# A change to a kernel

A Trainium2 kernel in raw Bass. Each change is traced through the code before it is run; then its result is given, and at the end why.

## The inputs

The reference program's inputs, by name, type and shape:

~~~text
x: float32 [64, 64, 512]
cond_1024: float32 [64, 256]
L0_cond_W3: float32 [256, 512]
L0_cond_b3: float32 [512]
L0_cond_W2: float32 [512, 512]
L0_cond_b2: float32 [512]
L0_ffn_W_base: float32 [512, 512]
L0_ffn_b_base: float32 [512]
L0_ffn_A_s: float32 [512, 16]
L0_ffn_B_s: float32 [16, 512]
L0_ffn_A_r: float32 [6, 512, 16]
L0_ffn_B_r: float32 [6, 16, 512]
L0_ffn_W_router: float32 [512, 6]
L0_ffn_b_router: float32 [6]
~~~

## The kernel

This version passes the check below.

~~~python
import concourse.bass as bass
from concourse import mybir
from contextlib import ExitStack
def adaln_ffn(nc, x, cond, W3, b3, W2, b2, W_base, b_base, A_s, B_s, A_r, B_r, W_router, b_router, out):
    F32 = mybir.dt.float32
    F32R = mybir.dt.float32r
    ALU = mybir.AluOpType
    ACT = mybir.ActivationFunctionType
    AX = mybir.AxisListType
    P = 128
    B, N, D = x.shape
    Q = cond.shape[1]
    E, _, R = A_r.shape
    KC = D // P
    QC = Q // P
    TG = 512
    TT = TG // P
    BG = TG // N
    NG = B * N // TG
    ONE = E
    SH = 16
    RO = 32
    assert ONE < SH and SH + R <= RO and RO + E * R == P and TT == KC and NG % 2 == 0
    x_groups = x.rearrange("b n d -> (b n) d").rearrange("(g t p) d -> g p t d", t=TT, p=P)
    out_groups = out.rearrange("b n d -> (b n) d").rearrange("(g t p) d -> g p t d", t=TT, p=P)
    ctx = ExitStack()
    with ctx:
        def sb(name, shape, dt=F32):
            return ctx.enter_context(nc.sbuf_tensor(name, shape, dt))
        def bank(name):
            return ctx.enter_context(nc.psum_tensor(name, [P, 512], F32))
        def sem(name):
            return ctx.enter_context(nc.semaphore(name))
        x_nat = [sb(f"x_nat{i}", [P, TT, D]) for i in range(2)]
        out_nat = [sb(f"out_nat{i}", [P, TT, D]) for i in range(2)]
        vsum = [sb(f"vsum{i}", [P, BG]) for i in range(2)]
        x1_sum = [sb(f"x1_sum{i}", [P, TG]) for i in range(2)]
        x1_full = [sb(f"x1_full{i}", [P, TG]) for i in range(2)]
        x1_hi = [sb(f"x1_hi{i}", [P, KC, TG], F32R) for i in range(2)]
        x1_lo = [sb(f"x1_lo{i}", [P, KC, TG], F32R) for i in range(2)]
        y_full = [sb(f"y_full{i}", [P, TG]) for i in range(2)]
        y_hi = sb("y_hi", [P, KC, TG], F32R)
        y_lo = sb("y_lo", [P, KC, TG], F32R)
        h_sb = sb("h_sb", [P, TG])
        hw_full = sb("hw_full", [P, TG])
        hw_hi = sb("hw_hi", [P, TG], F32R)
        hw_lo = sb("hw_lo", [P, TG], F32R)
        W2_f = sb("W2_f", [P, KC, D])
        Wb_f = sb("Wb_f", [P, KC, D])
        Wd_f = sb("Wd_f", [P, KC, P])
        Wu_f = sb("Wu_f", [P, D])
        W2_hi = sb("W2_hi", [P, KC, D], F32R)
        W2_lo = sb("W2_lo", [P, KC, D], F32R)
        Wb_hi = sb("Wb_hi", [P, KC, D], F32R)
        Wb_lo = sb("Wb_lo", [P, KC, D], F32R)
        Wd_hi = sb("Wd_hi", [P, KC, P], F32R)
        Wd_lo = sb("Wd_lo", [P, KC, P], F32R)
        Wu_hi = sb("Wu_hi", [P, D], F32R)
        Wu_lo = sb("Wu_lo", [P, D], F32R)
        W3_sb = sb("W3_sb", [P, QC, D])
        cond_sb = sb("cond_sb", [B, Q])
        condT = sb("condT", [P, QC, B])
        qT = sb("qT", [P, KC, B])
        b3_sb = sb("b3_sb", [P, KC])
        b2_sb = sb("b2_sb", [P, KC])
        h_bias = sb("h_bias", [P, 1])
        ident = sb("ident", [P, P])
        earlier = sb("earlier", [P, E, E])
        lmax = sb("lmax", [P, TT])
        logit = sb("logit", [P, TT, E])
        diff = sb("diff", [P, TT, E, E])
        tie = sb("tie", [P, TT, E, E])
        beats = sb("beats", [P, TT, E, E])
        rank = sb("rank", [P, TT, E])
        expo = sb("expo", [P, TT, E])
        expo_top = sb("expo_top", [P, TT, E])
        den = sb("den", [P, TT])
        rden = sb("rden", [P, TT])
        w_nat = sb("w_nat", [P, TT, P])
        prod = [bank(f"prod{i}") for i in range(4)]
        xT = [bank(f"xT{i}") for i in range(2)]
        hT = bank("hT")
        gate_ps = bank("gate_ps")
        h_nat = gate_ps[:, :].rearrange("p (t r) -> p t r", r=P)
        gate_logits = h_nat[:, :, 0:E]
        x_loaded = [sem(f"x_loaded{i}") for i in range(2)]
        stored = [sem(f"stored{i}") for i in range(2)]
        cond_loaded, W3_loaded, b3_loaded, b2_loaded = sem("cond_loaded"), sem("W3_loaded"), sem("b3_loaded"), sem("b2_loaded")
        W2_loaded, Wb_loaded, Wd_loaded, Wu_loaded = sem("W2_loaded"), sem("Wb_loaded"), sem("Wd_loaded"), sem("Wu_loaded")
        bias_loaded = sem("bias_loaded")
        zeroed, ident_ready, const_ready = sem("zeroed"), sem("ident_ready"), sem("const_ready")
        bias_ready = sem("bias_ready")
        condT_done, condT_copied, q_done, qT_ready = sem("condT_done"), sem("condT_copied"), sem("q_done"), sem("qT_ready")
        W_hi_ready, W_lo_ready = sem("W_hi_ready"), sem("W_lo_ready")
        xT_done, vsum_ready, x1_sum_ready, x1_full_ready = sem("xT_done"), sem("vsum_ready"), sem("x1_sum_ready"), sem("x1_full_ready")
        x1_hi_ready, x1_lo_ready = sem("x1_hi_ready"), sem("x1_lo_ready")
        m1_done, y_full_ready, y_hi_ready, y_lo_ready = sem("m1_done"), sem("y_full_ready"), sem("y_hi_ready"), sem("y_lo_ready")
        h_done, h_ready = sem("h_done"), sem("h_ready")
        logits_done, logit_ready, expo_ready, gate_step = sem("logits_done"), sem("logit_ready"), sem("expo_ready"), sem("gate_step")
        w_ready, wT_done = sem("w_ready"), sem("wT_done")
        hw_ready, hw_hi_ready, hw_lo_ready = sem("hw_ready"), sem("hw_hi_ready"), sem("hw_lo_ready")
        m2_done, out_ready = sem("m2_done"), sem("out_ready")
        NW2, NWB = KC, 2 * KC
        NWD, NWU = 2 * KC + 1, 2 * KC + 2
        GATE_STEPS = 8
        block = ctx.enter_context(nc.Block())
        def per_batch(ap):
            return ap.rearrange("p (b n) -> p b n", n=N)
        def steps(eng, step):
            step(0, 0, first=True, last=False)
            with eng.Fori(0, (NG - 2) // 2) as pair:
                for half in range(2):
                    step(pair * 2 + (1 + half), (1 + half) % 2, first=False, last=False)
            step(NG - 1, (NG - 1) % 2, first=False, last=True)
        @block.sync
        def _(sp):
            sp.dma_start(cond_sb[:, :], cond).then_inc(cond_loaded, 16)
            sp.dma_start(W3_sb[:, :, :], W3.rearrange("(k p) d -> p k d", p=P)).then_inc(W3_loaded, 16)
            sp.dma_start(x_nat[0][:, :, :], x_groups[0]).then_inc(x_loaded[0], 16)
            sp.dma_start(W2_f[:, :, :], W2.rearrange("(k p) d -> p k d", p=P)).then_inc(W2_loaded, 16)
            sp.dma_start(x_nat[1][:, :, :], x_groups[1]).then_inc(x_loaded[1], 16)
            sp.dma_start(Wb_f[:, :, :], W_base.rearrange("(k p) d -> p k d", p=P)).then_inc(Wb_loaded, 16)
            def step(g, par, load):
                for t in range(TT):
                    sp.wait_ge(out_ready, TT * g + t + 1)
                    sp.dma_start(out_groups[g, :, t, :] if isinstance(g, int) else
                                 out_groups[bass.ds(g, 1), :, t, :].rearrange("a p d -> (a p) d"),
                                 out_nat[par][:, t, :]).then_inc(stored[par], 16)
                if load:
                    sp.dma_start(x_nat[par][:, :, :],
                                 x_groups[g + 2] if isinstance(g, int) else
                                 x_groups[bass.ds(g + 2, 1)].rearrange("a p t d -> (a p) t d")).then_inc(x_loaded[par], 16)
            step(0, 0, True)
            with sp.Fori(0, (NG - 4) // 2) as pair:
                for half in range(2):
                    step(pair * 2 + (1 + half), (1 + half) % 2, True)
            for g in range(NG - 3, NG):
                step(g, g % 2, g + 2 < NG)
            for par in range(2):
                sp.wait_ge(stored[par], 16 * TT * (NG // 2))
        @block.gpsimd
        def _(pool):
            nc.gpsimd.memset(ident[:, :], 0.0).then_inc(zeroed, 1)
            nc.gpsimd.memset(earlier[:, :, :], 1.0).then_inc(zeroed, 1)
            nc.gpsimd.memset(Wd_f[:, :, :], 0.0).then_inc(zeroed, 1)
            nc.gpsimd.memset(Wu_f[:, :], 0.0).then_inc(zeroed, 1)
            pool.wait_ge(zeroed, 2)
            nc.gpsimd.affine_select(out=ident[:, :], in_=ident[:, :], compare_op=ALU.not_equal, fill=1.0,
                                    base=0, pattern=[[-1, P]], channel_multiplier=1).then_inc(ident_ready, 1)
            nc.gpsimd.affine_select(out=earlier[:, :, :], in_=earlier[:, :, :], compare_op=ALU.is_gt, fill=0.0,
                                    base=0, pattern=[[1, E], [-1, E]], channel_multiplier=0).then_inc(const_ready, 1)
            nc.gpsimd.memset(w_nat[:, :, 0:RO], 0.0).then_inc(zeroed, 1)
            pool.wait_ge(zeroed, 5)
            nc.gpsimd.memset(w_nat[:, :, ONE:ONE + 1], 1.0).then_inc(const_ready, 1)
            nc.gpsimd.memset(w_nat[:, :, SH:SH + R], 1.0).then_inc(const_ready, 1)
            def scale(g, c):
                n = KC * g + c
                pool.wait_ge(x1_sum_ready, n + 1)
                if not (isinstance(g, int) and n < 2):
                    pool.wait_ge(x1_lo_ready, n - 1)
                nc.gpsimd.tensor_tensor(per_batch(x1_full[c % 2][:, :]), per_batch(x1_sum[c % 2][:, :]),
                                        qT[:, c, bass.ds(BG * g, BG)].unsqueeze(2).to_broadcast([P, BG, N]),
                                        ALU.mult).then_inc(x1_full_ready, 1)
            pool.wait_ge(qT_ready, KC)
            for c in range(KC):
                scale(0, c)
            for c in range(KC):
                scale(1, c)
            with pool.Fori(2, NG) as g:
                for c in range(KC):
                    scale(g, c)
        @block.scalar
        def _(act):
            act.dma_start(b3_sb[:, :], b3.rearrange("(k p) -> p k", p=P), allow_slow_non_contiguous=True).then_inc(b3_loaded, 16)
            act.dma_start(b2_sb[:, :], b2.rearrange("(k p) -> p k", p=P), allow_slow_non_contiguous=True).then_inc(b2_loaded, 16)
            act.wait_ge(zeroed, 4)
            act.dma_start(Wd_f[:, :, 0:E], W_router.rearrange("(k p) e -> p k e", p=P)).then_inc(Wd_loaded, 16)
            act.dma_start(Wd_f[:, :, SH:SH + R], A_s.rearrange("(k p) r -> p k r", p=P)).then_inc(Wd_loaded, 16)
            for e in range(E):
                act.dma_start(Wd_f[:, :, RO + R * e:RO + R * (e + 1)],
                              A_r[e].rearrange("(k p) r -> p k r", p=P)).then_inc(Wd_loaded, 16)
            act.dma_start(Wu_f[ONE:ONE + 1, :], b_base.rearrange("(a d) -> a d", a=1)).then_inc(Wu_loaded, 16)
            act.dma_start(Wu_f[SH:SH + R, :], B_s).then_inc(Wu_loaded, 16)
            act.dma_start(Wu_f[RO:P, :], B_r.rearrange("e r d -> (e r) d")).then_inc(Wu_loaded, 16)
            act.wait_ge(ident_ready, 1)
            nc.scalar.activation(h_bias[:, :], ident[:, ONE:ONE + 1], ACT.Copy).then_inc(bias_ready, 1)
            act.wait_ge(bias_ready, 1)
            act.dma_start(h_bias[0:E, :], b_router.rearrange("(e a) -> e a", a=1)).then_inc(bias_loaded, 16)
            act.wait_ge(condT_done, 1)
            nc.scalar.activation(condT[:, :, :], hT[:, 0:QC * B].rearrange("p (k b) -> p k b", b=B),
                                 ACT.Copy).then_inc(condT_copied, 1)
            act.wait_ge(b3_loaded, 16)
            act.wait_ge(q_done, 1)
            for c in range(KC):
                nc.scalar.activation(qT[:, c, :], gate_ps[:, c * B:(c + 1) * B], ACT.Relu,
                                     bias=b3_sb[:, c:c + 1]).then_inc(qT_ready, 1)
            def x1_split(g, par, c):
                act.wait_ge(x1_full_ready, KC * g + c + 1)
                nc.scalar.activation(x1_hi[par][:, c, :], x1_full[c % 2][:, :], ACT.Copy).then_inc(x1_hi_ready, 1)
            def relu(g, m, first):
                n = KC * g + m
                act.wait_ge(m1_done, n + 1)
                if not (first and m < 2):
                    act.wait_ge(y_lo_ready, n - 1)
                nc.scalar.activation(y_full[m % 2][:, :], prod[m][:, :], ACT.Relu,
                                     bias=b2_sb[:, m:m + 1]).then_inc(y_full_ready, 1)
                nc.scalar.activation(y_hi[:, m, :], prod[m][:, :], ACT.Relu,
                                     bias=b2_sb[:, m:m + 1]).then_inc(y_hi_ready, 1)
            act.wait_ge(W2_loaded, 16)
            for k in range(KC):
                nc.scalar.activation(W2_hi[:, k, :], W2_f[:, k, :], ACT.Copy).then_inc(W_hi_ready, 1)
            for c in range(KC):
                x1_split(0, 0, c)
            act.wait_ge(Wb_loaded, 16)
            for k in range(KC):
                nc.scalar.activation(Wb_hi[:, k, :], Wb_f[:, k, :], ACT.Copy).then_inc(W_hi_ready, 1)
            act.wait_ge(Wd_loaded, 16 * (2 + E))
            nc.scalar.activation(Wd_hi[:, :, :], Wd_f[:, :, :], ACT.Copy).then_inc(W_hi_ready, 1)
            act.wait_ge(Wu_loaded, 48)
            nc.scalar.activation(Wu_hi[:, :], Wu_f[:, :], ACT.Copy).then_inc(W_hi_ready, 1)
            act.wait_ge(b2_loaded, 16)
            act.wait_ge(bias_loaded, 16)
            def step(g, par, first, last):
                for m in range(KC):
                    relu(g, m, first)
                if not last:
                    x1_split(g + 1, 1 - par, 0)
                act.wait_ge(h_done, g + 1)
                if not first:
                    act.wait_ge(hw_ready, g)
                nc.scalar.activation(h_sb[:, :], hT[:, :], ACT.Identity, bias=h_bias[:, 0:1]).then_inc(h_ready, 1)
                if not last:
                    x1_split(g + 1, 1 - par, 1)
                act.wait_ge(logit_ready, g + 1)
                nc.scalar.activation(expo[:, :, :], logit[:, :, :], ACT.Exp).then_inc(expo_ready, 1)
                if not last:
                    x1_split(g + 1, 1 - par, 2)
                    x1_split(g + 1, 1 - par, 3)
                act.wait_ge(hw_ready, g + 1)
                nc.scalar.activation(hw_hi[:, :], hw_full[:, :], ACT.Copy).then_inc(hw_hi_ready, 1)
            steps(act, step)
        @block.vector
        def _(dve):
            def x1_sums(g, c, first=False):
                n = KC * g + c
                dve.wait_ge(xT_done, n + 1)
                nc.vector.tensor_reduce(vsum[c % 2][:, :], per_batch(xT[c % 2][:, :]), AX.X,
                                        ALU.add).then_inc(vsum_ready, 1)
                dve.wait_ge(vsum_ready, n + 1)
                if not (first and c < 2):
                    dve.wait_ge(x1_full_ready, n - 1)
                nc.vector.scalar_tensor_tensor(
                    out=per_batch(x1_sum[c % 2][:, :]), in0=per_batch(xT[c % 2][:, :]), scalar=float(N),
                    in1=vsum[c % 2][:, :].unsqueeze(2).to_broadcast([P, BG, N]),
                    op0=ALU.mult, op1=ALU.add).then_inc(x1_sum_ready, 1)
            def x1_rest(g, par, c):
                dve.wait_ge(x1_hi_ready, KC * g + c + 1)
                nc.vector.tensor_tensor(x1_lo[par][:, c, :], x1_full[c % 2][:, :],
                                        x1_hi[par][:, c, :].bitcast(F32), ALU.subtract).then_inc(x1_lo_ready, 1)
            def y_rest(g, m):
                dve.wait_ge(y_hi_ready, KC * g + m + 1)
                nc.vector.tensor_tensor(y_lo[:, m, :], y_full[m % 2][:, :],
                                        y_hi[:, m, :].bitcast(F32), ALU.subtract).then_inc(y_lo_ready, 1)
            def W_rest(lo, full, hi, n):
                dve.wait_ge(W_hi_ready, n)
                nc.vector.tensor_tensor(lo, full, hi.bitcast(F32), ALU.subtract).then_inc(W_lo_ready, 1)
            for c in range(KC):
                x1_sums(0, c, first=True)
                W_rest(W2_lo[:, c, :], W2_f[:, c, :], W2_hi[:, c, :], c + 1)
                x1_rest(0, 0, c)
            for k in range(KC):
                W_rest(Wb_lo[:, k, :], Wb_f[:, k, :], Wb_hi[:, k, :], NW2 + k + 1)
            W_rest(Wd_lo[:, :, :], Wd_f[:, :, :], Wd_hi[:, :, :], NWD)
            W_rest(Wu_lo[:, :], Wu_f[:, :], Wu_hi[:, :], NWU)
            dve.wait_ge(const_ready, 3)
            def rank_experts(g):
                done = GATE_STEPS * g
                dve.wait_ge(logits_done, g + 1)
                nc.vector.tensor_reduce(lmax[:, :], gate_logits, AX.X, ALU.max).then_inc(gate_step, 1)
                dve.wait_ge(gate_step, done + 1)
                nc.vector.tensor_tensor(logit[:, :, :], gate_logits,
                                        lmax[:, :].unsqueeze(2).to_broadcast([P, TT, E]),
                                        ALU.subtract).then_inc(logit_ready, 1)
                dve.wait_ge(logit_ready, g + 1)
                nc.vector.tensor_tensor(diff[:, :, :, :],
                                        logit[:, :, :].unsqueeze(2).to_broadcast([P, TT, E, E]),
                                        logit[:, :, :].unsqueeze(3).to_broadcast([P, TT, E, E]),
                                        ALU.subtract).then_inc(gate_step, 1)
                dve.wait_ge(gate_step, done + 2)
                flat = "p t e j -> p t (e j)"
                nc.vector.scalar_tensor_tensor(
                    out=tie[:, :, :, :].rearrange(flat), in0=diff[:, :, :, :].rearrange(flat), scalar=0.0,
                    in1=earlier[:, :, :].rearrange("p e j -> p (e j)").unsqueeze(1).to_broadcast([P, TT, E * E]),
                    op0=ALU.is_ge, op1=ALU.mult).then_inc(gate_step, 1)
                dve.wait_ge(gate_step, done + 3)
                nc.vector.scalar_tensor_tensor(
                    out=beats[:, :, :, :].rearrange(flat), in0=diff[:, :, :, :].rearrange(flat), scalar=0.0,
                    in1=tie[:, :, :, :].rearrange(flat), op0=ALU.is_gt, op1=ALU.max).then_inc(gate_step, 1)
                dve.wait_ge(gate_step, done + 4)
                nc.vector.tensor_reduce(rank[:, :, :], beats[:, :, :, :], AX.X, ALU.add).then_inc(gate_step, 1)
            def gates(g, first):
                done = GATE_STEPS * g
                dve.wait_ge(expo_ready, g + 1)
                nc.vector.tensor_reduce(den[:, :], expo[:, :, :], AX.X, ALU.add).then_inc(gate_step, 1)
                dve.wait_ge(gate_step, done + 6)
                nc.vector.scalar_tensor_tensor(out=expo_top[:, :, :], in0=rank[:, :, :], scalar=1.5,
                                               in1=expo[:, :, :], op0=ALU.is_lt, op1=ALU.mult).then_inc(gate_step, 1)
                nc.vector.reciprocal(rden[:, :], den[:, :]).then_inc(gate_step, 1)
                dve.wait_ge(gate_step, done + 8)
                if not first:
                    dve.wait_ge(wT_done, g)
                nc.vector.tensor_tensor(w_nat[:, :, RO:P].rearrange("p t (e r) -> p t e r", r=R),
                                        expo_top[:, :, :].unsqueeze(3).to_broadcast([P, TT, E, R]),
                                        rden[:, :].unsqueeze(2).unsqueeze(3).to_broadcast([P, TT, E, R]),
                                        ALU.mult).then_inc(w_ready, 1)
            def step(g, par, first, last):
                for m in range(3):
                    y_rest(g, m)
                if not last:
                    x1_sums(g + 1, 0)
                y_rest(g, 3)
                if not last:
                    x1_sums(g + 1, 1)
                    x1_rest(g + 1, 1 - par, 0)
                rank_experts(g)
                if not last:
                    x1_sums(g + 1, 2)
                    x1_rest(g + 1, 1 - par, 1)
                gates(g, first)
                if not last:
                    x1_sums(g + 1, 3)
                    x1_rest(g + 1, 1 - par, 2)
                    x1_rest(g + 1, 1 - par, 3)
                dve.wait_ge(wT_done, g + 1)
                if not first:
                    dve.wait_ge(hw_hi_ready, g)
                nc.vector.tensor_tensor(hw_full[:, :], h_sb[:, :], gate_ps[:, :], ALU.mult).then_inc(hw_ready, 1)
                dve.wait_ge(hw_hi_ready, g + 1)
                nc.vector.tensor_tensor(hw_lo[:, :], hw_full[:, :], hw_hi[:, :].bitcast(F32),
                                        ALU.subtract).then_inc(hw_lo_ready, 1)
                if not first:
                    if isinstance(g, int):
                        dve.wait_ge(stored[par], 16 * TT * (g // 2))
                    elif par == 0:
                        dve.wait_ge(stored[par], 8 * TT * g)
                    else:
                        dve.wait_ge(stored[par], 8 * TT * (g - 1))
                for t in range(TT):
                    dve.wait_ge(m2_done, TT * g + t + 1)
                    nc.vector.tensor_tensor(out_nat[par][:, t, :], prod[t][:, :], x_nat[par][:, t, :],
                                            ALU.add).then_inc(out_ready, 1)
            steps_dve = step
            steps_dve(0, 0, first=True, last=False)
            def later(eng):
                with eng.Fori(0, (NG - 4) // 2) as pair:
                    for half in range(2):
                        steps_dve(pair * 2 + (2 + half), half % 2, first=False, last=False)
            def step1():
                steps_dve(1, 1, first=False, last=False)
            step1()
            later(dve)
            for g in range(NG - 2, NG):
                steps_dve(g, g % 2, first=False, last=g == NG - 1)
        @block.tensor
        def _(pe):
            pe.wait_ge(ident_ready, 1)
            pe.wait_ge(cond_loaded, 16)
            for k in range(QC):
                last = nc.tensor.transpose(hT[:, k * B:(k + 1) * B], cond_sb[:, k * P:(k + 1) * P], ident[0:B, 0:B])
            last.then_inc(condT_done, 1)
            def transpose_x(g, par, c, first=False):
                if c == 0:
                    if isinstance(g, int):
                        pe.wait_ge(x_loaded[par], 16 * (g // 2 + 1))
                    elif par == 0:
                        pe.wait_ge(x_loaded[par], 8 * g + 16)
                    else:
                        pe.wait_ge(x_loaded[par], 8 * g + 8)
                if not (first and c < 2):
                    pe.wait_ge(x1_sum_ready, KC * g + c - 1)
                for t in range(TT):
                    mm = nc.tensor.transpose(xT[c % 2][:, t * P:(t + 1) * P],
                                             x_nat[par][:, t, c * P:(c + 1) * P], ident[:, :])
                mm.then_inc(xT_done, 1)
            def product(psum, terms, start, stop):
                for i, (lhsT, rhs) in enumerate(terms):
                    mm = nc.tensor.matmul(psum, lhsT, rhs, start=start and i == 0,
                                          stop=stop and i == len(terms) - 1)
                return mm
            def m1(g, par, m, first):
                cols = slice(m * P, (m + 1) * P)
                if not first:
                    pe.wait_ge(out_ready, TT * (g - 1) + m + 1)
                for k in range(KC):
                    if m == 0:
                        pe.wait_ge(x1_lo_ready, KC * g + k + 1)
                    if first:
                        pe.wait_ge(W_lo_ready, k + 1)
                    mm = product(prod[m][:, :], [(W2_hi[:, k, cols], x1_hi[par][:, k, :]),
                                                 (W2_hi[:, k, cols], x1_lo[par][:, k, :]),
                                                 (W2_lo[:, k, cols], x1_hi[par][:, k, :])], k == 0, k == KC - 1)
                mm.then_inc(m1_done, 1)
            def h(g, first):
                if first:
                    pe.wait_ge(W_lo_ready, NWU)
                else:
                    pe.wait_ge(h_ready, g)
                for k in range(KC):
                    pe.wait_ge(y_lo_ready, KC * g + k + 1)
                    mm = product(hT[:, :], [(Wd_hi[:, k, :], y_hi[:, k, :]),
                                            (Wd_hi[:, k, :], y_lo[:, k, :]),
                                            (Wd_lo[:, k, :], y_hi[:, k, :])], k == 0, k == KC - 1)
                mm.then_inc(h_done, 1)
            def m2(g, t):
                toks = slice(t * P, (t + 1) * P)
                for k in range(KC):
                    product(prod[t][:, :], [(y_hi[:, k, toks], Wb_hi[:, k, :]),
                                            (y_hi[:, k, toks], Wb_lo[:, k, :]),
                                            (y_lo[:, k, toks], Wb_hi[:, k, :])], k == 0, False)
            def up(t):
                toks = slice(t * P, (t + 1) * P)
                product(prod[t][:, :], [(hw_hi[:, toks], Wu_hi[:, :]),
                                        (hw_hi[:, toks], Wu_lo[:, :]),
                                        (hw_lo[:, toks], Wu_hi[:, :])], False, True).then_inc(m2_done, 1)
            pe.wait_ge(W3_loaded, 16)
            pe.wait_ge(condT_copied, 1)
            for c in range(KC):
                for k in range(QC):
                    last = nc.tensor.matmul(gate_ps[:, c * B:(c + 1) * B], W3_sb[:, k, c * P:(c + 1) * P],
                                            condT[:, k, :], start=(k == 0), stop=(k == QC - 1))
            last.then_inc(q_done, 1)
            for c in range(KC):
                transpose_x(0, 0, c, first=True)
            def step(g, par, first, last):
                for m in range(KC):
                    m1(g, par, m, first)
                    if not last and m >= 2:
                        transpose_x(g + 1, 1 - par, m - 2)
                h(g, first)
                m2(g, 0)
                pe.wait_ge(h_ready, g + 1)
                if not first:
                    pe.wait_ge(hw_ready, g)
                for t in range(TT):
                    mm = nc.tensor.transpose(h_nat[:, t, :], h_sb[:, t * P:(t + 1) * P], ident[:, :])
                mm.then_inc(logits_done, 1)
                if not last:
                    transpose_x(g + 1, 1 - par, 2)
                m2(g, 1)
                if not last:
                    transpose_x(g + 1, 1 - par, 3)
                m2(g, 2)
                pe.wait_ge(w_ready, g + 1)
                for t in range(TT):
                    mm = nc.tensor.transpose(gate_ps[:, t * P:(t + 1) * P], w_nat[:, t, :], ident[:, :])
                mm.then_inc(wT_done, 1)
                m2(g, 3)
                pe.wait_ge(hw_lo_ready, g + 1)
                for t in range(TT):
                    up(t)
            steps(pe, step)
_INS = ['x', 'cond_1024', 'L0_cond_W3', 'L0_cond_b3', 'L0_cond_W2', 'L0_cond_b2', 'L0_ffn_W_base', 'L0_ffn_b_base',
        'L0_ffn_A_s', 'L0_ffn_B_s', 'L0_ffn_A_r', 'L0_ffn_B_r', 'L0_ffn_W_router', 'L0_ffn_b_router']
_OUTS = [((64, 64, 512), 'float32')]
def kernel(**inputs):
    import numpy as _np
    import concourse.bacc as _bacc
    from concourse import mybir as _mybir
    from concourse.bass_utils import run_bass_kernel_spmd as _run
    nc = _bacc.Bacc("TRN2", target_bir_lowering=False, num_devices=1)
    arrays, args = {}, []
    for name in _INS:
        a = _np.ascontiguousarray(inputs[name])
        arrays[f"in_{name}_dram"] = a
        args.append(nc.dram_tensor(f"in_{name}_dram", a.shape, _mybir.dt.from_np(a.dtype), kind="ExternalInput").ap())
    for i, (shape, dtype) in enumerate(_OUTS):
        dt = _mybir.dt.from_np(_np.dtype(dtype))
        args.append(nc.dram_tensor(f"out_{i}_dram", shape, dt, kind="ExternalOutput").ap())
    adaln_ffn(nc, *args)
    r = _run(nc, [arrays], core_ids=[0])
    return r.results[0]["out_0_dram"]
~~~

## The check

Each version is built for the chip and then run in the instruction-level simulator with its race detector on. The run must end, and the outputs must be finite and agree with the reference within bounds. A version can fail by a data race, a semaphore race, a deadlock, NaN or inf, wrong values, a read of memory that it has not written, or a refusal by the build. The simulator fills memory that was never written with NaN and refuses most reads of bytes that still belong to an earlier tile.

## Change 1, to the kernel above

~~~diff
--- before.py
+++ after.py
@@ -17,11 +17,14 @@
     TT = TG // P
     BG = TG // N
     NG = B * N // TG
+    S = 32
+    NQ = P // S
     ONE = E
     SH = 16
     RO = 32
     assert ONE < SH and SH + R <= RO and RO + E * R == P and TT == KC and NG % 2 == 0
     x_groups = x.rearrange("b n d -> (b n) d").rearrange("(g t p) d -> g p t d", t=TT, p=P)
+    x_quarters = x.rearrange("b n d -> (b n) d").rearrange("(g b i) (q f) -> g q i b f", b=TG // S, i=S, q=NQ)
     out_groups = out.rearrange("b n d -> (b n) d").rearrange("(g t p) d -> g p t d", t=TT, p=P)
     ctx = ExitStack()
     with ctx:
@@ -32,6 +35,8 @@
         def sem(name):
             return ctx.enter_context(nc.semaphore(name))
         x_nat = [sb(f"x_nat{i}", [P, TT, D]) for i in range(2)]
+        x_quart = [sb(f"x_quart{i}", [P, TG // S, KC * S]) for i in range(2)]
+        xT = [sb(f"xT{i}", [P, TG]) for i in range(2)]
         out_nat = [sb(f"out_nat{i}", [P, TT, D]) for i in range(2)]
         vsum = [sb(f"vsum{i}", [P, BG]) for i in range(2)]
         x1_sum = [sb(f"x1_sum{i}", [P, TG]) for i in range(2)]
@@ -78,12 +83,13 @@
         rden = sb("rden", [P, TT])
         w_nat = sb("w_nat", [P, TT, P])
         prod = [bank(f"prod{i}") for i in range(4)]
-        xT = [bank(f"xT{i}") for i in range(2)]
         hT = bank("hT")
+        logit_ps = bank("logit_ps")
         gate_ps = bank("gate_ps")
-        h_nat = gate_ps[:, :].rearrange("p (t r) -> p t r", r=P)
+        h_nat = logit_ps[:, :].rearrange("p (t r) -> p t r", r=P)
         gate_logits = h_nat[:, :, 0:E]
         x_loaded = [sem(f"x_loaded{i}") for i in range(2)]
+        quart_loaded = [sem(f"quart_loaded{i}") for i in range(2)]
         stored = [sem(f"stored{i}") for i in range(2)]
         cond_loaded, W3_loaded, b3_loaded, b2_loaded = sem("cond_loaded"), sem("W3_loaded"), sem("b3_loaded"), sem("b2_loaded")
         W2_loaded, Wb_loaded, Wd_loaded, Wu_loaded = sem("W2_loaded"), sem("Wb_loaded"), sem("Wd_loaded"), sem("Wu_loaded")
@@ -92,7 +98,7 @@
         bias_ready = sem("bias_ready")
         condT_done, condT_copied, q_done, qT_ready = sem("condT_done"), sem("condT_copied"), sem("q_done"), sem("qT_ready")
         W_hi_ready, W_lo_ready = sem("W_hi_ready"), sem("W_lo_ready")
-        xT_done, vsum_ready, x1_sum_ready, x1_full_ready = sem("xT_done"), sem("vsum_ready"), sem("x1_sum_ready"), sem("x1_full_ready")
+        xT_ready, vsum_ready, x1_sum_ready, x1_full_ready = sem("xT_ready"), sem("vsum_ready"), sem("x1_sum_ready"), sem("x1_full_ready")
         x1_hi_ready, x1_lo_ready = sem("x1_hi_ready"), sem("x1_lo_ready")
         m1_done, y_full_ready, y_hi_ready, y_lo_ready = sem("m1_done"), sem("y_full_ready"), sem("y_hi_ready"), sem("y_lo_ready")
         h_done, h_ready = sem("h_done"), sem("h_ready")
@@ -100,12 +106,13 @@
         w_ready, wT_done = sem("w_ready"), sem("wT_done")
         hw_ready, hw_hi_ready, hw_lo_ready = sem("hw_ready"), sem("hw_hi_ready"), sem("hw_lo_ready")
         m2_done, out_ready = sem("m2_done"), sem("out_ready")
-        NW2, NWB = KC, 2 * KC
-        NWD, NWU = 2 * KC + 1, 2 * KC + 2
+        NWD, NWU = KC + 1, 2 * KC + 2
         GATE_STEPS = 8
         block = ctx.enter_context(nc.Block())
         def per_batch(ap):
             return ap.rearrange("p (b n) -> p b n", n=N)
+        def nth(g, par, unit):
+            return (g - par) * (unit // 2) + unit
         def steps(eng, step):
             step(0, 0, first=True, last=False)
             with eng.Fori(0, (NG - 2) // 2) as pair:
@@ -114,28 +121,41 @@
             step(NG - 1, (NG - 1) % 2, first=False, last=True)
         @block.sync
         def _(sp):
+            def at(groups, g):
+                if isinstance(g, int):
+                    return groups[g]
+                view = groups[bass.ds(g, 1)]
+                return view.rearrange("a p t d -> (a p) t d") if len(view.shape) == 4 else \
+                    view.rearrange("a q p t d -> (a q) p t d")
+            def load_quarters(g, par):
+                quarters = at(x_quarters, g)
+                for q in range(NQ):
+                    sp.dma_start(x_quart[par][q * S:(q + 1) * S, :, :], quarters[q]).then_inc(quart_loaded[par], 16)
             sp.dma_start(cond_sb[:, :], cond).then_inc(cond_loaded, 16)
             sp.dma_start(W3_sb[:, :, :], W3.rearrange("(k p) d -> p k d", p=P)).then_inc(W3_loaded, 16)
+            load_quarters(0, 0)
+            sp.dma_start(W2_f[:, :, :], W2.rearrange("(p c) n -> p c n", c=KC)).then_inc(W2_loaded, 16)
+            sp.dma_start(b2_sb[:, :], b2.rearrange("(k p) -> p k", p=P), allow_slow_non_contiguous=True).then_inc(b2_loaded, 16)
+            sp.dma_start(Wb_f[:, :, :], W_base.rearrange("(k p) d -> p k d", p=P)).then_inc(Wb_loaded, 16)
+            load_quarters(1, 1)
             sp.dma_start(x_nat[0][:, :, :], x_groups[0]).then_inc(x_loaded[0], 16)
-            sp.dma_start(W2_f[:, :, :], W2.rearrange("(k p) d -> p k d", p=P)).then_inc(W2_loaded, 16)
-            sp.dma_start(x_nat[1][:, :, :], x_groups[1]).then_inc(x_loaded[1], 16)
-            sp.dma_start(Wb_f[:, :, :], W_base.rearrange("(k p) d -> p k d", p=P)).then_inc(Wb_loaded, 16)
-            def step(g, par, load):
+            def step(g, par):
+                if not (isinstance(g, int) and g + 2 >= NG):
+                    sp.wait_ge(xT_ready, KC * g + KC)
+                    load_quarters(g + 2, par)
+                if not (isinstance(g, int) and g + 1 >= NG):
+                    if not (isinstance(g, int) and g == 0):
+                        sp.wait_ge(out_ready, TT * g)
+                    sp.dma_start(x_nat[1 - par][:, :, :], at(x_groups, g + 1)).then_inc(x_loaded[1 - par], 16)
                 for t in range(TT):
                     sp.wait_ge(out_ready, TT * g + t + 1)
-                    sp.dma_start(out_groups[g, :, t, :] if isinstance(g, int) else
-                                 out_groups[bass.ds(g, 1), :, t, :].rearrange("a p d -> (a p) d"),
-                                 out_nat[par][:, t, :]).then_inc(stored[par], 16)
-                if load:
-                    sp.dma_start(x_nat[par][:, :, :],
-                                 x_groups[g + 2] if isinstance(g, int) else
-                                 x_groups[bass.ds(g + 2, 1)].rearrange("a p t d -> (a p) t d")).then_inc(x_loaded[par], 16)
-            step(0, 0, True)
+                    sp.dma_start(at(out_groups, g)[:, t, :], out_nat[par][:, t, :]).then_inc(stored[par], 16)
+            step(0, 0)
             with sp.Fori(0, (NG - 4) // 2) as pair:
                 for half in range(2):
-                    step(pair * 2 + (1 + half), (1 + half) % 2, True)
+                    step(pair * 2 + (1 + half), (1 + half) % 2)
             for g in range(NG - 3, NG):
-                step(g, g % 2, g + 2 < NG)
+                step(g, g % 2)
             for par in range(2):
                 sp.wait_ge(stored[par], 16 * TT * (NG // 2))
         @block.gpsimd
@@ -161,9 +181,23 @@
                 nc.gpsimd.tensor_tensor(per_batch(x1_full[c % 2][:, :]), per_batch(x1_sum[c % 2][:, :]),
                                         qT[:, c, bass.ds(BG * g, BG)].unsqueeze(2).to_broadcast([P, BG, N]),
                                         ALU.mult).then_inc(x1_full_ready, 1)
+            def W_rest(lo, full, hi, n):
+                pool.wait_ge(W_hi_ready, n)
+                nc.gpsimd.tensor_tensor(lo, full, hi.bitcast(F32), ALU.subtract).then_inc(W_lo_ready, 1)
+            pool.dma_start(b3_sb[:, :], b3.rearrange("(p c) -> p c", c=KC)).then_inc(b3_loaded, 16)
+            pool.dma_start(Wd_f[:, :, 0:E], W_router.rearrange("(k p) e -> p k e", p=P)).then_inc(Wd_loaded, 16)
+            pool.dma_start(Wd_f[:, :, SH:SH + R], A_s.rearrange("(k p) r -> p k r", p=P)).then_inc(Wd_loaded, 16)
+            for e in range(E):
+                pool.dma_start(Wd_f[:, :, RO + R * e:RO + R * (e + 1)],
+                               A_r[e].rearrange("(k p) r -> p k r", p=P)).then_inc(Wd_loaded, 16)
             pool.wait_ge(qT_ready, KC)
             for c in range(KC):
                 scale(0, c)
+                W_rest(W2_lo[:, c, :], W2_f[:, c, :], W2_hi[:, c, :], c + 1)
+            W_rest(Wd_lo[:, :, :], Wd_f[:, :, :], Wd_hi[:, :, :], KC + 1)
+            for k in range(KC):
+                W_rest(Wb_lo[:, k, :], Wb_f[:, k, :], Wb_hi[:, k, :], KC + 2 + k)
+            W_rest(Wu_lo[:, :], Wu_f[:, :], Wu_hi[:, :], 2 * KC + 2)
             for c in range(KC):
                 scale(1, c)
             with pool.Fori(2, NG) as g:
@@ -171,14 +205,7 @@
                     scale(g, c)
         @block.scalar
         def _(act):
-            act.dma_start(b3_sb[:, :], b3.rearrange("(k p) -> p k", p=P), allow_slow_non_contiguous=True).then_inc(b3_loaded, 16)
-            act.dma_start(b2_sb[:, :], b2.rearrange("(k p) -> p k", p=P), allow_slow_non_contiguous=True).then_inc(b2_loaded, 16)
             act.wait_ge(zeroed, 4)
-            act.dma_start(Wd_f[:, :, 0:E], W_router.rearrange("(k p) e -> p k e", p=P)).then_inc(Wd_loaded, 16)
-            act.dma_start(Wd_f[:, :, SH:SH + R], A_s.rearrange("(k p) r -> p k r", p=P)).then_inc(Wd_loaded, 16)
-            for e in range(E):
-                act.dma_start(Wd_f[:, :, RO + R * e:RO + R * (e + 1)],
-                              A_r[e].rearrange("(k p) r -> p k r", p=P)).then_inc(Wd_loaded, 16)
             act.dma_start(Wu_f[ONE:ONE + 1, :], b_base.rearrange("(a d) -> a d", a=1)).then_inc(Wu_loaded, 16)
             act.dma_start(Wu_f[SH:SH + R, :], B_s).then_inc(Wu_loaded, 16)
             act.dma_start(Wu_f[RO:P, :], B_r.rearrange("e r d -> (e r) d")).then_inc(Wu_loaded, 16)
@@ -186,9 +213,6 @@
             nc.scalar.activation(h_bias[:, :], ident[:, ONE:ONE + 1], ACT.Copy).then_inc(bias_ready, 1)
             act.wait_ge(bias_ready, 1)
             act.dma_start(h_bias[0:E, :], b_router.rearrange("(e a) -> e a", a=1)).then_inc(bias_loaded, 16)
-            act.wait_ge(condT_done, 1)
-            nc.scalar.activation(condT[:, :, :], hT[:, 0:QC * B].rearrange("p (k b) -> p k b", b=B),
-                                 ACT.Copy).then_inc(condT_copied, 1)
             act.wait_ge(b3_loaded, 16)
             act.wait_ge(q_done, 1)
             for c in range(KC):
@@ -209,13 +233,12 @@
             act.wait_ge(W2_loaded, 16)
             for k in range(KC):
                 nc.scalar.activation(W2_hi[:, k, :], W2_f[:, k, :], ACT.Copy).then_inc(W_hi_ready, 1)
-            for c in range(KC):
-                x1_split(0, 0, c)
+                x1_split(0, 0, k)
+            act.wait_ge(Wd_loaded, 16 * (2 + E))
+            nc.scalar.activation(Wd_hi[:, :, :], Wd_f[:, :, :], ACT.Copy).then_inc(W_hi_ready, 1)
             act.wait_ge(Wb_loaded, 16)
             for k in range(KC):
                 nc.scalar.activation(Wb_hi[:, k, :], Wb_f[:, k, :], ACT.Copy).then_inc(W_hi_ready, 1)
-            act.wait_ge(Wd_loaded, 16 * (2 + E))
-            nc.scalar.activation(Wd_hi[:, :, :], Wd_f[:, :, :], ACT.Copy).then_inc(W_hi_ready, 1)
             act.wait_ge(Wu_loaded, 48)
             nc.scalar.activation(Wu_hi[:, :], Wu_f[:, :], ACT.Copy).then_inc(W_hi_ready, 1)
             act.wait_ge(b2_loaded, 16)
@@ -223,27 +246,29 @@
             def step(g, par, first, last):
                 for m in range(KC):
                     relu(g, m, first)
+                    if not last and m:
+                        x1_split(g + 1, 1 - par, m - 1)
                 if not last:
-                    x1_split(g + 1, 1 - par, 0)
+                    x1_split(g + 1, 1 - par, KC - 1)
                 act.wait_ge(h_done, g + 1)
                 if not first:
                     act.wait_ge(hw_ready, g)
                 nc.scalar.activation(h_sb[:, :], hT[:, :], ACT.Identity, bias=h_bias[:, 0:1]).then_inc(h_ready, 1)
-                if not last:
-                    x1_split(g + 1, 1 - par, 1)
                 act.wait_ge(logit_ready, g + 1)
                 nc.scalar.activation(expo[:, :, :], logit[:, :, :], ACT.Exp).then_inc(expo_ready, 1)
-                if not last:
-                    x1_split(g + 1, 1 - par, 2)
-                    x1_split(g + 1, 1 - par, 3)
                 act.wait_ge(hw_ready, g + 1)
                 nc.scalar.activation(hw_hi[:, :], hw_full[:, :], ACT.Copy).then_inc(hw_hi_ready, 1)
             steps(act, step)
         @block.vector
         def _(dve):
-            def x1_sums(g, c, first=False):
+            dve.wait_ge(condT_done, 1)
+            nc.vector.tensor_copy(condT[:, :, :], hT[:, 0:QC * B].rearrange("p (k b) -> p k b", b=B)).then_inc(condT_copied, 1)
+            def x1_sums(g, par, c, first=False):
                 n = KC * g + c
-                dve.wait_ge(xT_done, n + 1)
+                if c == 0:
+                    dve.wait_ge(quart_loaded[par], nth(g, par, 16 * NQ))
+                nc.vector.transpose(xT[c % 2][:, :], x_quart[par][:, :, :].rearrange("p b (i c) -> p c b i", c=KC)[:, c]).then_inc(xT_ready, 1)
+                dve.wait_ge(xT_ready, n + 1)
                 nc.vector.tensor_reduce(vsum[c % 2][:, :], per_batch(xT[c % 2][:, :]), AX.X,
                                         ALU.add).then_inc(vsum_ready, 1)
                 dve.wait_ge(vsum_ready, n + 1)
@@ -261,17 +286,11 @@
                 dve.wait_ge(y_hi_ready, KC * g + m + 1)
                 nc.vector.tensor_tensor(y_lo[:, m, :], y_full[m % 2][:, :],
                                         y_hi[:, m, :].bitcast(F32), ALU.subtract).then_inc(y_lo_ready, 1)
-            def W_rest(lo, full, hi, n):
-                dve.wait_ge(W_hi_ready, n)
-                nc.vector.tensor_tensor(lo, full, hi.bitcast(F32), ALU.subtract).then_inc(W_lo_ready, 1)
             for c in range(KC):
-                x1_sums(0, c, first=True)
-                W_rest(W2_lo[:, c, :], W2_f[:, c, :], W2_hi[:, c, :], c + 1)
-                x1_rest(0, 0, c)
-            for k in range(KC):
-                W_rest(Wb_lo[:, k, :], Wb_f[:, k, :], Wb_hi[:, k, :], NW2 + k + 1)
-            W_rest(Wd_lo[:, :, :], Wd_f[:, :, :], Wd_hi[:, :, :], NWD)
-            W_rest(Wu_lo[:, :], Wu_f[:, :], Wu_hi[:, :], NWU)
+                x1_sums(0, 0, c, first=True)
+                if c:
+                    x1_rest(0, 0, c - 1)
+            x1_rest(0, 0, KC - 1)
             dve.wait_ge(const_ready, 3)
             def rank_experts(g):
                 done = GATE_STEPS * g
@@ -314,23 +333,16 @@
                                         rden[:, :].unsqueeze(2).unsqueeze(3).to_broadcast([P, TT, E, R]),
                                         ALU.mult).then_inc(w_ready, 1)
             def step(g, par, first, last):
-                for m in range(3):
+                for m in range(KC):
                     y_rest(g, m)
+                    if not last:
+                        x1_sums(g + 1, 1 - par, m)
+                        if m:
+                            x1_rest(g + 1, 1 - par, m - 1)
                 if not last:
-                    x1_sums(g + 1, 0)
-                y_rest(g, 3)
-                if not last:
-                    x1_sums(g + 1, 1)
-                    x1_rest(g + 1, 1 - par, 0)
+                    x1_rest(g + 1, 1 - par, KC - 1)
                 rank_experts(g)
-                if not last:
-                    x1_sums(g + 1, 2)
-                    x1_rest(g + 1, 1 - par, 1)
                 gates(g, first)
-                if not last:
-                    x1_sums(g + 1, 3)
-                    x1_rest(g + 1, 1 - par, 2)
-                    x1_rest(g + 1, 1 - par, 3)
                 dve.wait_ge(wT_done, g + 1)
                 if not first:
                     dve.wait_ge(hw_hi_ready, g)
@@ -338,29 +350,20 @@
                 dve.wait_ge(hw_hi_ready, g + 1)
                 nc.vector.tensor_tensor(hw_lo[:, :], hw_full[:, :], hw_hi[:, :].bitcast(F32),
                                         ALU.subtract).then_inc(hw_lo_ready, 1)
-                if not first:
-                    if isinstance(g, int):
-                        dve.wait_ge(stored[par], 16 * TT * (g // 2))
-                    elif par == 0:
-                        dve.wait_ge(stored[par], 8 * TT * g)
-                    else:
-                        dve.wait_ge(stored[par], 8 * TT * (g - 1))
+                if not (isinstance(g, int) and g < 2):
+                    dve.wait_ge(stored[par], (g - par) * (8 * TT))
+                dve.wait_ge(x_loaded[par], nth(g, par, 16))
                 for t in range(TT):
                     dve.wait_ge(m2_done, TT * g + t + 1)
                     nc.vector.tensor_tensor(out_nat[par][:, t, :], prod[t][:, :], x_nat[par][:, t, :],
                                             ALU.add).then_inc(out_ready, 1)
-            steps_dve = step
-            steps_dve(0, 0, first=True, last=False)
-            def later(eng):
-                with eng.Fori(0, (NG - 4) // 2) as pair:
-                    for half in range(2):
-                        steps_dve(pair * 2 + (2 + half), half % 2, first=False, last=False)
-            def step1():
-                steps_dve(1, 1, first=False, last=False)
-            step1()
-            later(dve)
-            for g in range(NG - 2, NG):
-                steps_dve(g, g % 2, first=False, last=g == NG - 1)
+            step(0, 0, first=True, last=False)
+            step(1, 1, first=False, last=False)
+            with dve.Fori(0, (NG - 4) // 2) as pair:
+                for half in range(2):
+                    step(pair * 2 + (2 + half), half, first=False, last=False)
+            step(NG - 2, 0, first=False, last=False)
+            step(NG - 1, 1, first=False, last=True)
         @block.tensor
         def _(pe):
             pe.wait_ge(ident_ready, 1)
@@ -368,41 +371,35 @@
             for k in range(QC):
                 last = nc.tensor.transpose(hT[:, k * B:(k + 1) * B], cond_sb[:, k * P:(k + 1) * P], ident[0:B, 0:B])
             last.then_inc(condT_done, 1)
-            def transpose_x(g, par, c, first=False):
-                if c == 0:
-                    if isinstance(g, int):
-                        pe.wait_ge(x_loaded[par], 16 * (g // 2 + 1))
-                    elif par == 0:
-                        pe.wait_ge(x_loaded[par], 8 * g + 16)
-                    else:
-                        pe.wait_ge(x_loaded[par], 8 * g + 8)
-                if not (first and c < 2):
-                    pe.wait_ge(x1_sum_ready, KC * g + c - 1)
-                for t in range(TT):
-                    mm = nc.tensor.transpose(xT[c % 2][:, t * P:(t + 1) * P],
-                                             x_nat[par][:, t, c * P:(c + 1) * P], ident[:, :])
-                mm.then_inc(xT_done, 1)
             def product(psum, terms, start, stop):
                 for i, (lhsT, rhs) in enumerate(terms):
                     mm = nc.tensor.matmul(psum, lhsT, rhs, start=start and i == 0,
                                           stop=stop and i == len(terms) - 1)
                 return mm
-            def m1(g, par, m, first):
+            def m1(g, par, m):
                 cols = slice(m * P, (m + 1) * P)
-                if not first:
-                    pe.wait_ge(out_ready, TT * (g - 1) + m + 1)
+                pe.wait_ge(out_ready, TT * (g - 1) + m + 1)
                 for k in range(KC):
                     if m == 0:
                         pe.wait_ge(x1_lo_ready, KC * g + k + 1)
-                    if first:
-                        pe.wait_ge(W_lo_ready, k + 1)
                     mm = product(prod[m][:, :], [(W2_hi[:, k, cols], x1_hi[par][:, k, :]),
                                                  (W2_hi[:, k, cols], x1_lo[par][:, k, :]),
                                                  (W2_lo[:, k, cols], x1_hi[par][:, k, :])], k == 0, k == KC - 1)
                 mm.then_inc(m1_done, 1)
+            def m1_first():
+                for k in range(KC):
+                    pe.wait_ge(W_lo_ready, k + 1)
+                    pe.wait_ge(x1_lo_ready, k + 1)
+                    for m in range(KC):
+                        cols = slice(m * P, (m + 1) * P)
+                        mm = product(prod[m][:, :], [(W2_hi[:, k, cols], x1_hi[0][:, k, :]),
+                                                     (W2_hi[:, k, cols], x1_lo[0][:, k, :]),
+                                                     (W2_lo[:, k, cols], x1_hi[0][:, k, :])], k == 0, k == KC - 1)
+                        if k == KC - 1:
+                            mm.then_inc(m1_done, 1)
             def h(g, first):
                 if first:
-                    pe.wait_ge(W_lo_ready, NWU)
+                    pe.wait_ge(W_lo_ready, NWD)
                 else:
                     pe.wait_ge(h_ready, g)
                 for k in range(KC):
@@ -411,9 +408,11 @@
                                             (Wd_hi[:, k, :], y_lo[:, k, :]),
                                             (Wd_lo[:, k, :], y_hi[:, k, :])], k == 0, k == KC - 1)
                 mm.then_inc(h_done, 1)
-            def m2(g, t):
+            def m2(t, first=False):
                 toks = slice(t * P, (t + 1) * P)
                 for k in range(KC):
+                    if first:
+                        pe.wait_ge(W_lo_ready, NWD + k + 1)
                     product(prod[t][:, :], [(y_hi[:, k, toks], Wb_hi[:, k, :]),
                                             (y_hi[:, k, toks], Wb_lo[:, k, :]),
                                             (y_lo[:, k, toks], Wb_hi[:, k, :])], k == 0, False)
@@ -426,35 +425,33 @@
             pe.wait_ge(condT_copied, 1)
             for c in range(KC):
                 for k in range(QC):
-                    last = nc.tensor.matmul(gate_ps[:, c * B:(c + 1) * B], W3_sb[:, k, c * P:(c + 1) * P],
+                    last = nc.tensor.matmul(gate_ps[:, c * B:(c + 1) * B],
+                                            W3_sb[:, k, :].rearrange("p (f c) -> p c f", c=KC)[:, c],
                                             condT[:, k, :], start=(k == 0), stop=(k == QC - 1))
             last.then_inc(q_done, 1)
-            for c in range(KC):
-                transpose_x(0, 0, c, first=True)
             def step(g, par, first, last):
-                for m in range(KC):
-                    m1(g, par, m, first)
-                    if not last and m >= 2:
-                        transpose_x(g + 1, 1 - par, m - 2)
+                if first:
+                    m1_first()
+                else:
+                    for m in range(KC):
+                        m1(g, par, m)
                 h(g, first)
-                m2(g, 0)
+                m2(0, first)
                 pe.wait_ge(h_ready, g + 1)
                 if not first:
-                    pe.wait_ge(hw_ready, g)
+                    pe.wait_ge(logit_ready, g)
                 for t in range(TT):
                     mm = nc.tensor.transpose(h_nat[:, t, :], h_sb[:, t * P:(t + 1) * P], ident[:, :])
                 mm.then_inc(logits_done, 1)
-                if not last:
-                    transpose_x(g + 1, 1 - par, 2)
-                m2(g, 1)
-                if not last:
-                    transpose_x(g + 1, 1 - par, 3)
-                m2(g, 2)
+                m2(1)
+                m2(2)
                 pe.wait_ge(w_ready, g + 1)
                 for t in range(TT):
                     mm = nc.tensor.transpose(gate_ps[:, t * P:(t + 1) * P], w_nat[:, t, :], ident[:, :])
                 mm.then_inc(wT_done, 1)
-                m2(g, 3)
+                m2(3)
+                if first:
+                    pe.wait_ge(W_lo_ready, NWU)
                 pe.wait_ge(hw_lo_ready, g + 1)
                 for t in range(TT):
                     up(t)
~~~

### Trace

1. The diff, in order.
- Shapes: `S=32`, `NQ=4`, view `x_quarters`.
- SBUF: `x_quart` x2 is new, and `xT` moves from PSUM to SBUF.
- PSUM: `xT` banks go, `logit_ps` arrives, and `h_nat` moves to it.
- Semaphores: `quart_loaded` is new, `xT_done` becomes `xT_ready`, `NWD` is renumbered, `nth` is added.
- sync: quarter loads, W2 as `(p c)`, a b2 load, and `x_nat` loaded one group ahead.
- gpsimd: b3 and Wd loads, and all `W_rest`.
- scalar: reordered `W_hi` copies and `x1_split`.
- vector: condT copy, 32x32 transposes, new step order, new `stored`/`x_loaded` waits.
- tensor: `transpose_x` removed, `m1_first`, strided W3, split W waits, `logit_ready` wait before `h_nat`.

2. Layout: does the block transpose give the intended rows? `x_quart[32q+i, b, f]` holds token 32b+i, feature 128q+f. With f=4i'+c, the blocks give `xT[32q+i', 32b+i]`, which is feature 4(32q+i')+c = 4p+c. W2 as `(p c) n -> p c n`, b3 as `(p c) -> p c`, and W3 columns `(f c)` all use 4p+c. The Trainium skill's VectorE page says that the transpose works in 32x32 blocks, which is exactly what is used. y keeps its `(k p)` order, and so do b2 and Wb. Values agree.

3. Loads of `x_quart`: four DMAs add 64 per group. `nth(g, par, 64)` is 64 at g=0 and 1, 128 at g=2, and 256 at g=7. Group g+2 is loaded after `sp.wait_ge(xT_ready, KC * g + KC)`, so after the four transposes of group g, which follow the earlier wait on `quart_loaded`. No foreign increment can fill that wait.

4. `x_nat`: group g+1 goes to `x_nat[1 - par]` after `out_ready >= 4g`, so after the reads of group g-1. `nth(g, par, 16)` is 16, 16, 32, 32, up to 64. `stored` waits: g=2 gives 2*32=64, which is one group of four stores; g=7 gives 192. With NG=8 the sync loop covers g=1..4 and the tail 5, 6, 7, where loads stop at the right groups. Closed.

5. `xT` overwrite: the removed PE wait on `x1_sum_ready` used to order it. Transpose n overwrites what `scalar_tensor_tensor` n-2 read. VectorE has already waited for `xT_ready >= n`, the completion of transpose n-1, issued after that reader. The PSUM page states that VectorE's queue is strict FIFO, and the retained `zeroed >= 2` test after four memsets already relies on a count standing for earlier instructions of one engine. The same argument covers `vsum`. RAW is closed by `dve.wait_ge(xT_ready, n + 1)`.

6. Weight counts: ACT raises `W_hi_ready` 1..4 for W2, 5 for Wd, 6..9 for Wb, 10 for Wu. Pool waits c+1, 5, 6..9, 10, and raises `W_lo_ready` in the same order. PE waits 1..4, NWD=5, 5+k+1=6..9, NWU=10. All match. The Wd DMAs follow Pool's `zeroed >= 5`, so the memset of `Wd_f` is finished.

7. Is there a cycle in the prologue? Pool scale 0 needs sum 0; W2 rest 0 needs ACT's first copy; split 0 needs scale 0; VectorE rest 0 needs split 0; scale 2 needs rest 0; sum 2 needs scale 0. Each precedes its user. Group 1 scaling follows Wu rest, which needs only loads and ACT copies.

8. Is there a cycle in a middle step? ACT: relu0, relu1, split0, relu2, split1, relu3, split2, split3. VectorE: y0, s0, y1, s1, r0, y2, s2, r1, y3, s3, r2, r3. relu2 needs y0, relu3 needs y1, scale2 needs s2 and r0, scale3 needs s3 and r1. No cycle. `x1_hi[1-par]` is written after relu 1 of group g, whose `m1_done` lies past m1 of g-1 on PE.

9. PSUM: four prod, `hT`, `logit_ps`, `gate_ps` make seven banks. `logit_ps` is rewritten after `logit_ready >= g`, with both readers done. `gate_ps` is rewritten after PE's previous `hw_lo_ready >= g`, past the `hw_full` read; in group 0 the `qT` reads precede through Pool. `hT` is reused after `condT_copied`. The four interleaved groups of `m1_first` lie in separate banks. Closed.

10. SBUF space, bytes per partition, with D=512, QC=8, B=64, N=64.
- x_nat 16384, x_quart 16384, xT 4096, out_nat 16384: 53248.
- x1_sum 4096, x1_full 4096, x1_hi 16384, x1_lo 16384: 94208.
- y_full 4096, y_hi 8192, y_lo 8192: 114688.
- h_sb 2048, hw 6144: 122880.
- Full weights 8192+8192+2048+2048: 143360.
- Split weights 16384+16384+4096+4096: 184320.
- W3_sb 16384, cond_sb 4096, condT 2048, qT 1024, ident 512, w_nat 2048: 210432.
The SBUF page leaves about 208 KiB, 212992 bytes, after the descriptor scratch. 2560 bytes remain.

11. Small tensors depend on E. The assert needs E*R=96, R<=16, E<16.
- E=6, R=16: earlier 144, diff/tie/beats 1728, logit/rank/expo/expo_top 384, vsum 64, b3+b2 32, h_bias 4, lmax/den/rden 48: 2404. Total 212836, 156 bytes below.
- E=8, R=12: diff/tie/beats alone take 3072, more than 2560. This does not fit, and larger E is worse.
- Rounding each tensor to 32 bytes at E=6 adds 28+32+16+48=124, leaving 32 bytes. Any constants that the builder keeps in SBUF come out of that. The printed code does not show the allocator's rounding.
The 20480 new bytes of `x_quart` and `xT` bring the total here; before, it was near 192400.

12. Operands: the transpose takes a 3-D `[P,16,32]` input and a 2-D output, both fp32 in SBUF; the Trainium skill does not say whether the builder accepts unequal ranks. Pool's operands are all SBUF, so its PSUM ban is not touched.

13. Ordering, counts and values all close. What remains is space: over the limit for E>=8, and at E=6 within 156 bytes, or 32 after rounding, before any constant of the builder. The forecast is a refusal for lack of SBUF, with real doubt because E=6 might just fit.

Verdict before the run: the build refuses it (chance of passing: 42 in 100).

### Result

The version passed the check.

## Why change 1 passed

A near version was refused by the build:

~~~text
AssertionError: matmul: the stationary operand (lhsT) lowers to [[1024, 128], [128, 4], [1, 32]], which must be a [K, M] pattern with exactly one free dimension (got 3 dims including the partition dim); slice or rearrange lhsT so its free dims merge (the compiler back end: "RHS AP can only have one free dimension")
  line 481, in kernel: adaln_ffn(nc, *args)
  line 372, in adaln_ffn: @block.tensor
  line 433, in _: last = nc.tensor.matmul(gate_ps[:, c * B:(c + 1) * B],
~~~

From that version to this one (the hunks that bear on the fault; 2 others are left out):

~~~diff
--- before.py
+++ after.py
@@ -26,6 +26,4 @@
     x_groups = x.rearrange("b n d -> (b n) d").rearrange("(g t p) d -> g p t d", t=TT, p=P)
     x_quarters = x.rearrange("b n d -> (b n) d").rearrange("(g b i) (q f) -> g q i b f", b=TG // S, i=S, q=NQ)
-    W2_quarters = W2.rearrange("(q c i) n -> q i c n", q=NQ, i=S)
-    b3_quarters = b3.rearrange("(q c i) -> q i c", q=NQ, i=S)
     out_groups = out.rearrange("b n d -> (b n) d").rearrange("(g t p) d -> g p t d", t=TT, p=P)
     ctx = ExitStack()
@@ -138,6 +135,5 @@
             sp.dma_start(W3_sb[:, :, :], W3.rearrange("(k p) d -> p k d", p=P)).then_inc(W3_loaded, 16)
             load_quarters(0, 0)
-            for q in range(NQ):
-                sp.dma_start(W2_f[q * S:(q + 1) * S, :, :], W2_quarters[q]).then_inc(W2_loaded, 16)
+            sp.dma_start(W2_f[:, :, :], W2.rearrange("(p c) n -> p c n", c=KC)).then_inc(W2_loaded, 16)
             sp.dma_start(b2_sb[:, :], b2.rearrange("(k p) -> p k", p=P), allow_slow_non_contiguous=True).then_inc(b2_loaded, 16)
             sp.dma_start(Wb_f[:, :, :], W_base.rearrange("(k p) d -> p k d", p=P)).then_inc(Wb_loaded, 16)
@@ -189,6 +185,5 @@
                 pool.wait_ge(W_hi_ready, n)
                 nc.gpsimd.tensor_tensor(lo, full, hi.bitcast(F32), ALU.subtract).then_inc(W_lo_ready, 1)
-            for q in range(NQ):
-                pool.dma_start(b3_sb[q * S:(q + 1) * S, :], b3_quarters[q], allow_slow_non_contiguous=True).then_inc(b3_loaded, 16)
+            pool.dma_start(b3_sb[:, :], b3.rearrange("(p c) -> p c", c=KC)).then_inc(b3_loaded, 16)
             pool.dma_start(Wd_f[:, :, 0:E], W_router.rearrange("(k p) e -> p k e", p=P)).then_inc(Wd_loaded, 16)
             pool.dma_start(Wd_f[:, :, SH:SH + R], A_s.rearrange("(k p) r -> p k r", p=P)).then_inc(Wd_loaded, 16)
@@ -219,5 +214,5 @@
             act.wait_ge(bias_ready, 1)
             act.dma_start(h_bias[0:E, :], b_router.rearrange("(e a) -> e a", a=1)).then_inc(bias_loaded, 16)
-            act.wait_ge(b3_loaded, 16 * NQ)
+            act.wait_ge(b3_loaded, 16)
             act.wait_ge(q_done, 1)
             for c in range(KC):
@@ -236,5 +231,5 @@
                 nc.scalar.activation(y_hi[:, m, :], prod[m][:, :], ACT.Relu,
                                      bias=b2_sb[:, m:m + 1]).then_inc(y_hi_ready, 1)
-            act.wait_ge(W2_loaded, 16 * NQ)
+            act.wait_ge(W2_loaded, 16)
             for k in range(KC):
                 nc.scalar.activation(W2_hi[:, k, :], W2_f[:, k, :], ACT.Copy).then_inc(W_hi_ready, 1)
@@ -273,5 +268,5 @@
                 if c == 0:
                     dve.wait_ge(quart_loaded[par], nth(g, par, 16 * NQ))
-                nc.vector.transpose(xT[c % 2][:, :], x_quart[par][:, :, c * S:(c + 1) * S]).then_inc(xT_ready, 1)
+                nc.vector.transpose(xT[c % 2][:, :], x_quart[par][:, :, :].rearrange("p b (i c) -> p c b i", c=KC)[:, c]).then_inc(xT_ready, 1)
                 dve.wait_ge(xT_ready, n + 1)
                 nc.vector.tensor_reduce(vsum[c % 2][:, :], per_batch(xT[c % 2][:, :]), AX.X,
@@ -432,5 +427,5 @@
                 for k in range(QC):
                     last = nc.tensor.matmul(gate_ps[:, c * B:(c + 1) * B],
-                                            W3_sb[:, k, :].rearrange("p (q c i) -> p c q i", q=NQ, i=S)[:, c],
+                                            W3_sb[:, k, :].rearrange("p (f c) -> p c f", c=KC)[:, c],
                                             condT[:, k, :], start=(k == 0), stop=(k == QC - 1))
             last.then_inc(q_done, 1)
~~~

The change feeds W3 to the PE as a strided stationary operand, and that is where it could most easily have been refused. The rule comes from the message: lhsT must be a [K, M] pattern with exactly one free dimension.

The near version's `rearrange("p (q c i) -> p c q i", q=NQ, i=S)[:, c]` lowered to `[[1024, 128], [128, 4], [1, 32]]`. Those two free dimensions cannot merge, because each run of 32 contiguous columns starts 128 columns after the start of the one before it.

The version that passed has `rearrange("p (f c) -> p c f", c=KC)[:, c]`, which is one dimension of step 4 and count 128.

Values stay right only if every user of the feature order moves with it. `(i c)` in the transpose input puts feature 4p+c on partition p of chunk c. `W2.rearrange("(p c) n -> p c n", c=KC)` and `b3.rearrange("(p c) -> p c", c=KC)` give the same index. The waits on b3 and W2 fall to 16 because each is now a single DMA.

Space also fits. The message's partition step of 1024 elements for `W3_sb` means QC*D = 1024, so with D=512 QC is 2. The large and small tensors then total 197524 bytes at E=8, under the about 208 KiB given by the Trainium skill's SBUF page.

On a chip. No chip run of this version is shown, and a pass in the simulator leaves that open.

The trace in hindsight. Step 10 went wrong with "QC=8". That number was apparently read from the name `cond_1024`, and no printed shape supports it. The near version's message gives QC=2, so `W3_sb` takes 4096 bytes, `cond_sb` 1024 and `condT` 512. The total was 16896 bytes too high: 193536 instead of 210432 before the small tensors.

Steps 11 and 13 then built a refusal on that guess. At E=8 the small tensors add 3988, leaving about 15,300 bytes free. Q was printed before the run, 256 in the shape of `cond_1024`, so the code could not support an overflow and the forecast should not have rested on one.

Step 12 asked about the ranks of the VectorE transpose but never visited the new lhsT. Step 2 used its `(f c)` columns only for values; its single free dimension was visible in the code. Step 5 partly leaned on the passing code's `zeroed` wait. The new `dve.wait_ge(xT_ready, n + 1)` and VectorE's in-order queue are the grounds that matter there.

To carry over. When a change permutes features through a strided matmul weight, reduce the lhsT slice to its steps and counts and check that one free dimension remains, then check that every producer and consumer uses the same index. Do not forecast an SBUF overflow from a dimension guessed out of an input's name.
